# A change to a kernel

A Trainium2 kernel in raw Bass. Each change is traced through the code before it is run; then its result is given, and at the end why.

## The inputs

From the reference program:

~~~python
kernel_name = 'mk_cond_resid_d2_seqx_r2_bf9d70'
~~~

The reference program's inputs, by name, type and shape:

~~~text
x: float32 [2, 2048, 512]
cond_1024: float32 [2, 512]
L0_cond_W_f: float32 [512, 512]
L0_cond_b_f: float32 [512]
L0_cond_W_i: float32 [512, 512]
L0_cond_b_i: float32 [512]
L0_cond_W_h: float32 [512, 512]
L0_cond_b_h: float32 [512]
L1_cond_Wx: float32 [512, 2048]
L1_cond_Wh: float32 [512, 2048]
L1_cond_b: float32 [2048]
~~~

## The kernel

This version passes the check below. Parts that the changes do not touch are left out, as marked.

~~~python
from contextlib import ExitStack
import concourse.bass as bass
from concourse import mybir
F32 = mybir.dt.float32
F16 = mybir.dt.float16
BF16 = mybir.dt.bfloat16
I32 = mybir.dt.int32
ALU = mybir.AluOpType
ACT = mybir.ActivationFunctionType
AX = mybir.AxisListType
RMAX = bass.bass_isa.ReduceOp.max
P = 128
BATCH, SEQ, D = 2, 2048, 512
NK = D // P
GATES = 4
NMG = NK * GATES
EPS = 1e-8
TC = 512
NTC = SEQ // TC
NW = 3
TILES = SEQ // P
XSLOTS = 8
CHUNK = 256
NCHUNK = SEQ // CHUNK
HALF = 4
BLOCK = 2 * HALF
NBLOCK = CHUNK // BLOCK
XW_STEP = GATES * BATCH
XW_PART = CHUNK * XW_STEP
XW_PAD = HALF * XW_STEP
NPART = 3
N_VEC = NW * NK + NMG + BATCH * NK
H_SCALE = 4096.0
G_COLS = 2 * BATCH
CELL, OUT = 0, 1
CLASS_GATES = ((0, 1, 3), (2,))
CLASS_COLS = (3 * G_COLS, G_COLS)
PE_ORDER = [(0, 0, CELL), (0, 0, OUT), (0, 2, CELL), (0, 2, OUT), (0, 1, CELL), (0, 1, OUT),
# ... lines 39 to 43 left out
DVE_ORDER = [("sum", 0), ("sum", 1), ("sum_o", 0), ("mul", 0), ("sum_o", 1), ("cell", 0), ("mul", 1),
# ... lines 45 to 47 left out
ACT_ORDER = [("cand", 0), ("sig", 0), ("cand", 1), ("sig", 1), ("sig_o", 0), ("sig_o", 1), ("tanh", 0),
             ("cand", 2), ("sig", 2), ("tanh", 1), ("sig_o", 2), ("cand", 3), ("sig", 3), ("tanh", 2),
             ("sig_o", 3), ("tanh", 3)]
CLASSES = [(m, c) for m in range(NK) for c in (CELL, OUT)]
LAST = {mc: max(i for i, (_, *to) in enumerate(PE_ORDER) if tuple(to) == mc) for mc in CLASSES}
PE_DONE = sorted(CLASSES, key=LAST.get)
SUM_OF = {CELL: "sum", OUT: "sum_o"}
def build(nc, x, cond, w_f, b_f, w_i, b_i, w_h, b_h, wx, wh, b1, out):
    ctx = ExitStack()
    with ctx:
        def sb(name, shape, dt):
            return ctx.enter_context(nc.sbuf_tensor(name, shape, dt))
        def sem(name):
            return ctx.enter_context(nc.semaphore(name))
        xT = sb("xT", [P, NK, BATCH, SEQ], F32)
# ... lines 63 to 68 left out
        rows8 = sb("rows8", [P, NK, D], F32)
        identf = sb("identf", [P, P], F32)
        identb = sb("identb", [P, P], BF16)
        vec_rows = sb("vec_rows", [N_VEC, P], F32)
        vecT = sb("vecT", [P, N_VEC], F32)
        bias1_scaled = sb("bias1_scaled", [P, GATES, NK], F32)
        scales = sb("scales", [P, 8], F32)
        h0_gates = sb("h0_gates", [P, NMG, BATCH], F32)
        biasT = vecT[:, 0:NW * NK].rearrange("p (w k) -> p w k", w=NW)
        bias1T = vecT[:, NW * NK:NW * NK + NMG].rearrange("p (g m) -> p g m", g=GATES)
        h0T = vecT[:, NW * NK + NMG:N_VEC].rearrange("p (b k) -> p b k", b=BATCH)
        wT = work[:, 0:NK * NW * D].rearrange("p (k w h) -> p k w h", k=NK, w=NW)
        ret = work[:, 6144:8192]
        new_info = work[:, 8192:10240]
        scaling = work[:, 10240:12288]
        hidden = wh_parts[:, :].bitcast(F32).rearrange("p (k t) -> p k t", k=NK)
        forget = small8[:, 0:2 * TC].rearrange("p (n t) -> p n t", n=2)
        inp = small8[:, 2 * TC:4 * TC].rearrange("p (n t) -> p n t", n=2)
        gate_sum, recip = pair_a[:, 0, :], pair_a[:, 1, :]
        forget_norm, input_norm = pair_b[:, 0, :], pair_b[:, 1, :]
        prefix = rows8[:, :, :].rearrange("p a b -> p (a b)")
        wh_f32 = wx_sb
        whp = wh_parts[:, :].rearrange("p (k n s j) -> p k n s j", k=NK, n=NMG, s=2)
        xw = work[:, :].bitcast(BF16)[:, 0:NK * NPART * (XW_PART + XW_PAD)]\
            .rearrange("p (m s c) -> p m s c", m=NK, s=NPART)
        hist = small8[:, :].rearrange("p (k b t) -> p k b t", k=NK, b=BATCH)
        h_parts = sb("h_parts", [P, 2, NK, G_COLS], F16)
        xs = sb("xs", [P, NK, NPART, XW_PAD], BF16)
# ... lines 97 to 102 left out
        ps = ctx.enter_context(nc.psum_tensor("ps", [P, 2, NK, 512], F32))
# ... lines 104 to 108 left out
        wh_in = sem("wh_in")
        wx_in = [sem(f"wx_in{k}") for k in range(NK)]
        vec_turned = sem("vec_turned")
        vec_ready = sem("vec_ready")
# ... lines 113 to 115 left out
        l0_products = sem("l0_products")
        l0_gates = sem("l0_gates")
        l0_recip = sem("l0_recip")
        l0_forget = sem("l0_forget")
        l0_ret = sem("l0_ret")
        l0_info = sem("l0_info")
        l0_step = sem("l0_step")
        l0_x1 = sem("l0_x1")
        wh_max = sem("wh_max")
        wh_max_all = sem("wh_max_all")
        scale_step = sem("scale_step")
        scales_ready = sem("scales_ready")
        wh_high = sem("wh_high")
        wh_low = sem("wh_low")
        h0_product = sem("h0_product")
        h0_ready = sem("h0_ready")
        state_zero = sem("state_zero")
        xw_product = sem("xw_product")
        xw_full = sem("xw_full")
        xw_step = sem("xw_step")
        xw_ready = sem("xw_ready")
        xs_first = sem("xs_first")
        pool_passed = sem("pool_passed")
        pe_passed = sem("pe_passed")
        y_ready = sem("y_ready")
        y_turned = sem("y_turned")
        y_rows = sem("y_rows")
        out_done = sem("out_done")
# ... lines 144 to 149 left out
        def place(t):
            return (t % BLOCK) // HALF, t % HALF
        def wait_gates(eng, t, m, c):
            s, i = place(t)
            eng.wait_ge(pe_gates[s], i * len(CLASSES) + PE_DONE.index((m, c)) + 1)
        def wait_act(eng, t, *instructions):
            s, i = place(t)
            eng.wait_ge(act_done[s], i * n_act + max(ACT_ORDER.index(x) for x in instructions) + 1)
        def wait_dve(eng, t, *instructions):
            s, i = place(t)
            eng.wait_ge(dve_done[s], i * n_dve + max(DVE_ORDER.index(x) for x in instructions) + 1)
        block = ctx.enter_context(nc.Block())
        @block.sync
        def _(sp):
            w_stage = wh_parts[:, :].bitcast(F32)[:, 0:NW * NK * D].rearrange("p (w c d) -> p w c d", w=NW, c=NK)
            for w, src in enumerate((w_f, w_i, w_h)):
                sp.dma_start(w_stage[:, w], src.rearrange("(c p) d -> p c d", p=P)).then_inc(w_in[w], 16)
            for n in range(BATCH * TILES // 4):
                b, q = divmod(n, TILES // 4)
                if n >= XSLOTS // 4:
                    sp.wait_ge(turned, NW * NK + 4 * (n - XSLOTS // 4 + 1))
                sp.dma_start(x_slots(work, n), x[b, q * 4 * P:(q + 1) * 4 * P, :]
                             .rearrange("(j p) d -> p j d", p=P)).then_inc(x_in[n], 16)
            sp.dma_start(wh_f32[:, :, :], wh.rearrange("(k p) n -> p k n", p=P)).then_inc(wh_in, 16)
            sp.wait_ge(h0_product, 1)
            for k in range(NK):
                sp.wait_ge(wh_low, k + 1)
                sp.dma_start(wx_sb[:, k, :], wx[k * P:(k + 1) * P, :]).then_inc(wx_in[k], 16)
            with sp.Fori(0, NCHUNK) as c:
                for q in range(4):
                    b, j = divmod(q, 2)
                    sp.wait_ge(y_rows, c * 4 + (q + 1) + 1)
                    sp.dma_start(out[b, bass.ds(c * CHUNK + j * P, P), :], rows8[:, q, :]).then_inc(out_done, 16)
            sp.wait_ge(out_done, NCHUNK * 4 * 16 + 16)
        @block.gpsimd
        def _(pool):
            for counted in (l0_ret, l0_forget, l0_info, l0_x1, y_turned, y_rows):
                pool.sem_inc(counted, 1)
            pool.sem_inc(out_done, 16)
            pool.memset(identf[:, :], 0.0).then_inc(consts, 1)
            pool.memset(identb[:, :], 0.0).then_inc(consts, 1)
            pool.wait_ge(consts, 2)
            for ident in (identf, identb):
                pool.affine_select(out=ident[:, :], in_=ident[:, :], compare_op=ALU.not_equal, fill=1.0,
                                   base=0, pattern=[[-1, P]], channel_multiplier=1).then_inc(consts, 1)
            pool.wait_ge(wh_max, 1)
            pool.partition_all_reduce(scales[:, 1:2], scales[:, 0:1], P, RMAX).then_inc(wh_max_all, 1)
            with pool.Fori(0, BATCH) as b:
                for n in range(NK * NTC):
                    pool.wait_ge(l0_recip, b * (NK * NTC) + (n + 1))
                    pool.wait_ge(l0_ret, b * (NK * NTC) + n + 1)
                    pool.tensor_tensor(forget_norm, forget[:, n % 2, :], recip, ALU.mult).then_inc(l0_forget, 1)
            with pool.Fori(0, NCHUNK) as c:
                pool.wait_ge(xw_ready, c * NMG + NMG)
                pool.sem_inc(pool_passed, 1)
                pool.tensor_copy(xs[:, :, :, :], xw[:, :, :, 0:XW_PAD]).then_inc(xs_first, 1)
                pool.wait_ge(y_turned, c * 4 + 1)
                pool.sem_inc(pool_passed, 1)
                with pool.Fori(0, NBLOCK) as blk:
                    for s in range(2):
                        pool.wait_ge(xs_added[s], 1)
                        pool.tensor_copy(xs[:, :, :, :], xw[:, :, :, bass.ds(blk * (2 * XW_PAD) + (1 + s) * XW_PAD, XW_PAD)])\
                            .then_inc(pool_done[s], 1)
                        wait_dve(pool, s * HALF + HALF - 1, *(("h", m) for m in range(NK)))
                        pool.tensor_copy(hist[:, :, :, bass.ds(blk * BLOCK + s * HALF, HALF)],
                                         h_half[:, s]).then_inc(pool_done[s], 1)
        @block.scalar
        def _(act):
# ... lines 218 to 229 left out
            with act.Fori(0, BATCH) as b:
                for n in range(NK * NTC):
                    m, q = divmod(n, NTC)
                    act.wait_ge(l0_products, b * (NK * NTC) + (n + 1))
                    if n >= 2:
                        act.wait_ge(l0_forget, b * (NK * NTC) + (n - 1) + 1)
                        act.wait_ge(l0_info, b * (NK * NTC) + (n - 1) + 1)
                    else:
                        act.wait_ge(l0_forget, b * (NK * NTC) + 1)
                        act.wait_ge(l0_info, b * (NK * NTC) + 1)
                    act.activation(forget[:, n % 2, :], ps[:, n % 2, 0, :], ACT.Sigmoid, bias=biasT[:, 0, m:m + 1])
                    act.activation(inp[:, n % 2, :], ps[:, n % 2, 1, :], ACT.Sigmoid, bias=biasT[:, 1, m:m + 1])\
                        .then_inc(l0_gates, 1)
                    act.wait_ge(l0_forget, b * (NK * NTC) + (n + 1) + 1)
                    if q == 0:
                        act.wait_ge(l0_x1, b * NK + m + 1)
                    act.activation(ret[:, q * TC:(q + 1) * TC], forget_norm, ACT.Copy, bias=EPS).then_inc(l0_ret, 1)
            act.wait_ge(scales_ready, 1)
            act.wait_ge(xw_step, BATCH * NK)
            for k in range(NK):
                act.activation(whp[:, k, :, 0, :],
                               wh_f32[:, k, :].rearrange("p (n j) -> p n j", n=NMG),
                               ACT.Copy, scale=scales[:, 4:5]).then_inc(wh_high, 1)
            act.wait_ge(h0_product, 1)
            act.activation(h0_gates[:, :, :], ps[:, 0, 0, 0:NMG * BATCH].rearrange("p (n b) -> p n b", b=BATCH),
                           ACT.Copy, scale=scales[:, 5:6]).then_inc(h0_ready, 1)
            unscale = act.alloc_register("unscale")
            act.reg_load(unscale, scales[0:1, 6:7].bitcast(I32))
            act.wait_ge(state_zero, 2)
            with act.Fori(0, NCHUNK) as c:
                for n in range(NMG):
                    act.wait_ge(xw_product, c * NMG + (n + 1))
                    if n >= 2:
                        act.wait_ge(xw_ready, c * NMG + (n - 1))
                    act.activation(pair_a[:, n % 2, :], ps[:, 1, n % 4, :], ACT.Identity,
                                   bias=bias1_scaled[:, n % GATES, n // GATES:n // GATES + 1], scale=scales[:, 5:6]).then_inc(xw_full, 1)
                with act.Fori(0, NBLOCK) as blk:
                    for t in range(BLOCK):
                        done = act_done[place(t)[0]]
# ... lines 269 to 281 left out
                            else:
                                wait_dve(act, t, ("cell", m))
                                act.activation(tanh_c[:, m, :], gc[:, m, 8:10], ACT.Tanh).then_inc(done, 1)
                act.wait_ge(out_done, c * (4 * 16) + 16)
                for q in range(4):
                    act.wait_ge(y_turned, c * 4 + (q + 1) + 1)
                    act.activation(rows8[:, q, :], ps[:, 0, q, :], ACT.Copy).then_inc(y_rows, 1)
        @block.vector
        def _(dve):
            for n in range(0, NW * NK + BATCH * TILES, 2):
                dve.wait_ge(turned, n + 1)
                dve.tensor_copy(turned_to(wT, xT, n), ps8[:, n % 8, :].rearrange("p (k t) -> p k t", k=NK))\
                    .then_inc(stored_dve, 1)
            dve.wait_ge(wh_in, 16)
            dve.tensor_reduce(scales[:, 0:1], wh_f32[:, :, :], axis=AX.XY, op=ALU.max,
                              apply_absolute_value=True).then_inc(wh_max, 1)
            dve.wait_ge(wh_max_all, 1)
            dve.tensor_scalar(scales[:, 2:3], scales[:, 1:2], 2.0 ** -46, 2.0 ** 100, ALU.max, ALU.min)\
                .then_inc(scale_step, 1)
            dve.wait_ge(scale_step, 1)
            dve.tensor_single_scalar(scales[:, 2:3].bitcast(I32), scales[:, 2:3].bitcast(I32), 0x7F800000,
                                     ALU.bitwise_and).then_inc(scale_step, 1)
            dve.wait_ge(scale_step, 2)
            dve.reciprocal(scales[:, 3:4], scales[:, 2:3]).then_inc(scale_step, 1)
# ... lines 306 to 312 left out
            dve.tensor_scalar(scales[:, 5:6], scales[:, 3:4], 2.0 ** 14 * H_SCALE, None, ALU.mult)\
                .then_inc(scale_step, 1)
            dve.tensor_scalar(scales[:, 6:7], scales[:, 2:3], 2.0 ** -14 / H_SCALE, None, ALU.mult)\
                .then_inc(scale_step, 1)
            dve.wait_ge(vec_ready, 1)
            dve.wait_ge(scale_step, 8)
            dve.tensor_scalar(bias1_scaled[:, :, :], bias1T, scales[:, 5:6], None, ALU.mult).then_inc(scales_ready, 1)
            per_tile, per_unit = 3, 4
            per_row = NK * (NTC * per_tile + per_unit)
            with dve.Fori(0, BATCH) as b:
                for m in range(NK):
                    first = m * (NTC * per_tile + per_unit)
                    for q in range(NTC):
                        n = m * NTC + q
                        base = first + q * per_tile
                        dve.wait_ge(l0_gates, b * (NK * NTC) + (n + 1))
                        dve.scalar_tensor_tensor(gate_sum, forget[:, n % 2, :], EPS, inp[:, n % 2, :],
                                                 ALU.add, ALU.add).then_inc(l0_step, 1)
                        dve.wait_ge(l0_step, b * per_row + (base + 1))
                        dve.wait_ge(l0_forget, b * (NK * NTC) + n + 1)
                        dve.reciprocal(recip, gate_sum).then_inc(l0_recip, 1)
                        dve.wait_ge(l0_recip, b * (NK * NTC) + (n + 1))
                        dve.tensor_tensor(input_norm, inp[:, n % 2, :], recip, ALU.mult).then_inc(l0_step, 1)
                        dve.wait_ge(l0_step, b * per_row + (base + 2))
                        dve.scalar_tensor_tensor(new_info[:, q * TC:(q + 1) * TC], ps[:, n % 2, 2, :],
                                                 biasT[:, 2, m:m + 1], input_norm, ALU.add, ALU.mult)\
                            .then_inc(l0_info, 1)
                        dve.engine_nop().then_inc(l0_step, 1)
                    base = first + NTC * per_tile
                    dve.wait_ge(l0_ret, b * (NK * NTC) + (m + 1) * NTC + 1)
                    dve.tensor_tensor_scan(scaling[:, ::-1], ret[:, ::-1], ret[:, ::-1], 1.0,
                                           ALU.mult, ALU.bypass).then_inc(l0_step, 1)
                    dve.tensor_tensor_scan(prefix, ret, ret, h0T[:, bass.ds(b, 1), m],
                                           ALU.mult, ALU.bypass).then_inc(l0_step, 1)
                    dve.wait_ge(l0_step, b * per_row + (base + 1))
                    dve.wait_ge(l0_info, b * (NK * NTC) + (m + 1) * NTC + 1)
                    dve.tensor_tensor(scaling, scaling, new_info, ALU.mult).then_inc(l0_step, 1)
                    dve.wait_ge(l0_step, b * per_row + (base + 3))
                    dve.tensor_tensor_scan(hidden[:, m, :], scaling, scaling, 0.0, ALU.add, ALU.bypass)\
                        .then_inc(l0_step, 1)
                    dve.wait_ge(l0_step, b * per_row + (base + 4))
                    dve.tensor_tensor(hidden[:, m, :], hidden[:, m, :], prefix, ALU.add).then_inc(l0_x1, 1)
                dve.wait_ge(l0_products, b * (NK * NTC) + NK * NTC)
                dve.wait_ge(l0_x1, b * NK + NK + 1)
                for m in range(NK):
                    dve.tensor_tensor(xT[:, m, bass.ds(b, 1), :].rearrange("p b t -> p (b t)"),
                                      xT[:, m, bass.ds(b, 1), :].rearrange("p b t -> p (b t)"),
                                      hidden[:, m, :], ALU.add).then_inc(xw_step, 1)
            for k in range(NK):
                dve.wait_ge(wh_high, k + 1)
                dve.scalar_tensor_tensor(whp[:, k, :, 1, :],
                                         wh_f32[:, k, :].rearrange("p (n j) -> p n j", n=NMG),
                                         scales[:, 4:5],
                                         whp[:, k, :, 0, :],
                                         ALU.mult, ALU.subtract).then_inc(wh_low, 1)
            dve.memset(h_parts[:, :, :, :], 0.0).then_inc(state_zero, 1)
            dve.memset(gc[:, :, :], 0.0).then_inc(state_zero, 1)
            dve.memset(xw[:, :, :, XW_PART:XW_PART + XW_PAD], 0.0).then_inc(scale_step, 1)
            dve.memset(scrap[:, 0:1], 0.0).then_inc(pe_gates[1], HALF * len(CLASSES))
            dve.memset(scrap[:, 1:2], 0.0).then_inc(act_done[1], HALF * n_act)
            dve.memset(scrap[:, 2:3], 0.0).then_inc(xs_added[1], 1)
            dve.memset(scrap[:, 3:4], 0.0).then_inc(pool_done[1], 2)
            dve.memset(scrap[:, 4:5], 0.0).then_inc(dve_done[1], HALF * n_dve)
            dve.wait_ge(h0_ready, 1)
            with dve.Fori(0, NCHUNK) as c:
                for n in range(NMG):
                    m, g = divmod(n, GATES)
                    full = pair_a[:, n % 2, :]
                    rest = pair_b[:, n % 2, :]
                    steps = BATCH * NK + c * (NMG * 4) + n * 4
                    def part(i):
                        at = (CLASS_GATES[CELL] + CLASS_GATES[OUT]).index(g)
                        return xw[:, m, i, 0:XW_PART].rearrange("p (t g b) -> p g b t", g=GATES, b=BATCH)[:, at]
                    def bt(ap):
                        return ap.rearrange("p (b t) -> p b t", b=BATCH)
                    dve.wait_ge(xw_full, c * NMG + (n + 1))
                    dve.tensor_tensor(bt(full)[:, :, 0], bt(full)[:, :, 0], h0_gates[:, n, :], ALU.add)\
                        .then_inc(xw_step, 1)
                    dve.wait_ge(xw_step, steps + 1)
                    dve.tensor_copy(part(0), bt(full)).then_inc(xw_step, 1)
                    dve.wait_ge(xw_step, steps + 2)
                    dve.tensor_tensor(bt(rest), bt(full), part(0), ALU.subtract).then_inc(xw_step, 1)
                    dve.wait_ge(xw_step, steps + 3)
                    dve.tensor_copy(part(1), bt(rest)).then_inc(xw_step, 1)
                    dve.wait_ge(xw_step, steps + 4)
                    dve.tensor_tensor(part(2), bt(rest), part(1), ALU.subtract).then_inc(xw_ready, 1)
                dve.memset(h0_gates[:, :, :], 0.0).then_inc(scale_step, 1)
                with dve.Fori(0, NBLOCK) as blk:
                    for t in range(BLOCK):
                        s, i = place(t)
# ... lines 403 to 445 left out
        def _(pe):
# ... lines 447 to 473 left out
            with pe.Fori(0, BATCH) as b:
                for n in range(NK * NTC):
# ... lines 476 to 480 left out
                    for w in range(NW):
                        for k in range(NK):
                            ins = pe.matmul(ps[:, n % 2, w, :], wT[:, k, w, m * P:(m + 1) * P],
                                            xT[:, k, bass.ds(b, 1), q * TC:(q + 1) * TC].rearrange("p b t -> p (b t)"),
                                            start=(k == 0), stop=(k == NK - 1))
                    ins.then_inc(l0_products, 1)
            pe.wait_ge(l0_info, BATCH * NK * NTC + 1)
            pe.wait_ge(wh_in, 16)
            for n in range(NMG):
                m, g = divmod(n, GATES)
                for k in range(NK):
                    ins = pe.matmul(ps[:, 0, 0, n * BATCH:(n + 1) * BATCH],
                                    wh_f32[:, k, g * D + m * P:g * D + (m + 1) * P], h0T[:, :, k],
                                    start=(k == 0), stop=(k == NK - 1))
            ins.then_inc(h0_product, 1)
            pe.wait_ge(wh_low, NK)
            pe.wait_ge(xw_step, BATCH * NK)
            pe.wait_ge(h0_ready, 1)
            pe.wait_ge(state_zero, 2)
            def add_inputs(m, cls):
                into = ps[:, cls, m, 0:HALF * CLASS_COLS[cls]]\
                    .rearrange("p (t g q b) -> p t g q b", t=HALF, q=2, b=BATCH)[:, :, :, 0, :]
                for i in range(NPART):
                    src = xs[:, m, i, :].rearrange("p (t g b) -> p t g b", g=GATES, b=BATCH)
                    src = src[:, :, 0:3, :] if cls == CELL else src[:, :, 3:4, :]
                    ins = pe.matmul(into, identb[:, :], src, start=(i == 0), stop=True, skip_group_check=True)
                return ins
            for k in range(NK):
                pe.wait_ge(wx_in[k], 16)
            with pe.Fori(0, NCHUNK) as c:
                wait_dve(pe, -1, DVE_ORDER[-1])
                for n in range(NMG):
                    m, g = divmod(n, GATES)
                    if n >= 4:
                        pe.wait_ge(xw_full, c * NMG + (n - 3))
                    for k in range(NK):
                        ins = pe.matmul(ps[:, 1, n % 4, :], wx_sb[:, k, g * D + m * P:g * D + (m + 1) * P],
                                        xT[:, k, :, bass.ds(c * CHUNK, CHUNK)],
                                        start=(k == 0), stop=(k == NK - 1))
                    ins.then_inc(xw_product, 1)
                pe.wait_ge(xw_full, c * NMG + NMG)
                pe.wait_ge(y_rows, c * 4 + 1)
                pe.wait_ge(xs_first, c + 1)
                pe.sem_inc(pe_passed, 1)
                with pe.Fori(0, NBLOCK) as blk:
                    for t in range(BLOCK):
                        s, i = place(t)
                        seen_k, seen_mc = set(), set()
                        for at, (k, m, cls) in enumerate(PE_ORDER):
# ... lines 530 to 547 left out
                                                    skip_group_check=True)
                            if at == LAST[m, cls]:
                                ins.then_inc(pe_gates[s], 1)
                pe.wait_ge(y_ready, c + 1)
                for q in range(4):
                    b, j = divmod(q, 2)
                    for k in range(NK):
                        ins = pe.transpose(ps[:, 0, q, k * P:(k + 1) * P], hist[:, k, b, j * P:(j + 1) * P],
                                           identf[:, :])
                    ins.then_inc(y_turned, 1)
def x_slots(work, n):
    at = NK * NW * D + (n % (XSLOTS // 4)) * 4 * D
    return work[:, at:at + 4 * D].rearrange("p (j d) -> p j d", j=4)
def turned_to(wT, xT, n):
    if n < NW * NK:
        w, h = divmod(n, NK)
        return wT[:, :, w, h * P:(h + 1) * P]
    b, j = divmod(n - NW * NK, TILES)
    return xT[:, :, b, j * P:(j + 1) * P]
_INS = ['x', 'cond_1024', 'L0_cond_W_f', 'L0_cond_b_f', 'L0_cond_W_i', 'L0_cond_b_i', 'L0_cond_W_h', 'L0_cond_b_h',
        'L1_cond_Wx', 'L1_cond_Wh', 'L1_cond_b']
def kernel(**inputs):
# ... lines 570 to 575 left out
    for name in _INS:
        a = _np.ascontiguousarray(inputs[name])
        arrays[f"in_{name}_dram"] = a
        args.append(nc.dram_tensor(f"in_{name}_dram", a.shape, _mybir.dt.from_np(a.dtype), kind="ExternalInput").ap())
    y = nc.dram_tensor("out_dram", (BATCH, SEQ, D), _mybir.dt.float32, kind="ExternalOutput").ap()
# ... lines 581 to 584 left out
~~~

## The check

Each version is built for the chip and then run in the instruction-level simulator with its race detector on. The run must end, and the outputs must be finite and agree with the reference within bounds. A version can fail by a data race, a semaphore race, a deadlock, NaN or inf, wrong values, a read of memory that it has not written, or a refusal by the build. The simulator fills memory that was never written with NaN and refuses most reads of bytes that still belong to an earlier tile.

## Change 1, to the kernel above

~~~diff
--- before.py
+++ after.py
@@ -22,7 +22,7 @@
 XSLOTS = 8
 CHUNK = 256
 NCHUNK = SEQ // CHUNK
-HALF = 4
+HALF = 8
 BLOCK = 2 * HALF
 NBLOCK = CHUNK // BLOCK
 XW_STEP = GATES * BATCH
@@ -30,6 +30,8 @@
 XW_PAD = HALF * XW_STEP
 NPART = 3
 N_VEC = NW * NK + NMG + BATCH * NK
+TURN_AT = 7
+OUT_FIRST = 5 * 16
 H_SCALE = 4096.0
 G_COLS = 2 * BATCH
 CELL, OUT = 0, 1
@@ -73,7 +75,9 @@
         vecT = sb("vecT", [P, N_VEC], F32)
         bias1_scaled = sb("bias1_scaled", [P, GATES, NK], F32)
         scales = sb("scales", [P, 8], F32)
-        h0_gates = sb("h0_gates", [P, NMG, BATCH], F32)
+        h0_gates = sb("h0_gates", [P, GATES, NK, BATCH], F32)
+        h0_parts = sb("h0_parts", [P, NK, NPART, BATCH], BF16)
+        h0_rest = sb("h0_rest", [P, BATCH, NK], F32)
         biasT = vecT[:, 0:NW * NK].rearrange("p (w k) -> p w k", w=NW)
         bias1T = vecT[:, NW * NK:NW * NK + NMG].rearrange("p (g m) -> p g m", g=GATES)
         h0T = vecT[:, NW * NK + NMG:N_VEC].rearrange("p (b k) -> p b k", b=BATCH)
@@ -86,7 +90,7 @@
         inp = small8[:, 2 * TC:4 * TC].rearrange("p (n t) -> p n t", n=2)
         gate_sum, recip = pair_a[:, 0, :], pair_a[:, 1, :]
         forget_norm, input_norm = pair_b[:, 0, :], pair_b[:, 1, :]
-        prefix = rows8[:, :, :].rearrange("p a b -> p (a b)")
+        summed = rows8[:, :, :].rearrange("p a b -> p (a b)")
         wh_f32 = wx_sb
         whp = wh_parts[:, :].rearrange("p (k n s j) -> p k n s j", k=NK, n=NMG, s=2)
         xw = work[:, :].bitcast(BF16)[:, 0:NK * NPART * (XW_PART + XW_PAD)]\
@@ -120,8 +124,13 @@
         l0_ret = sem("l0_ret")
         l0_info = sem("l0_info")
         l0_step = sem("l0_step")
-        l0_x1 = sem("l0_x1")
+        l0_scaling = sem("l0_scaling")
+        l0_summed = sem("l0_summed")
+        l0_hidden = sem("l0_hidden")
+        x1_ready = sem("x1_ready")
         wh_max = sem("wh_max")
+        wh_max_run = sem("wh_max_run")
+        h0_step = sem("h0_step")
         wh_max_all = sem("wh_max_all")
         scale_step = sem("scale_step")
         scales_ready = sem("scales_ready")
@@ -171,21 +180,20 @@
                 sp.dma_start(x_slots(work, n), x[b, q * 4 * P:(q + 1) * 4 * P, :]
                              .rearrange("(j p) d -> p j d", p=P)).then_inc(x_in[n], 16)
             sp.dma_start(wh_f32[:, :, :], wh.rearrange("(k p) n -> p k n", p=P)).then_inc(wh_in, 16)
-            sp.wait_ge(h0_product, 1)
             for k in range(NK):
                 sp.wait_ge(wh_low, k + 1)
                 sp.dma_start(wx_sb[:, k, :], wx[k * P:(k + 1) * P, :]).then_inc(wx_in[k], 16)
-            with sp.Fori(0, NCHUNK) as c:
+            with sp.Fori(1, NCHUNK + 1) as c:
                 for q in range(4):
                     b, j = divmod(q, 2)
-                    sp.wait_ge(y_rows, c * 4 + (q + 1) + 1)
-                    sp.dma_start(out[b, bass.ds(c * CHUNK + j * P, P), :], rows8[:, q, :]).then_inc(out_done, 16)
-            sp.wait_ge(out_done, NCHUNK * 4 * 16 + 16)
+                    sp.wait_ge(y_rows, c * 4 + (q + 1))
+                    sp.dma_start(out[b, bass.ds((c - 1) * CHUNK + j * P, P), :], rows8[:, q, :]).then_inc(out_done, 16)
+            sp.wait_ge(out_done, OUT_FIRST + NCHUNK * 4 * 16)
         @block.gpsimd
         def _(pool):
-            for counted in (l0_ret, l0_forget, l0_info, l0_x1, y_turned, y_rows):
+            for counted in (l0_ret, l0_info, l0_scaling):
                 pool.sem_inc(counted, 1)
-            pool.sem_inc(out_done, 16)
+            pool.sem_inc(out_done, OUT_FIRST)
             pool.memset(identf[:, :], 0.0).then_inc(consts, 1)
             pool.memset(identb[:, :], 0.0).then_inc(consts, 1)
             pool.wait_ge(consts, 2)
@@ -193,17 +201,17 @@
                 pool.affine_select(out=ident[:, :], in_=ident[:, :], compare_op=ALU.not_equal, fill=1.0,
                                    base=0, pattern=[[-1, P]], channel_multiplier=1).then_inc(consts, 1)
             pool.wait_ge(wh_max, 1)
-            pool.partition_all_reduce(scales[:, 1:2], scales[:, 0:1], P, RMAX).then_inc(wh_max_all, 1)
+            pool.partition_all_reduce(scales[:, 2:3], scales[:, 7:8], P, RMAX).then_inc(wh_max_all, 1)
             with pool.Fori(0, BATCH) as b:
-                for n in range(NK * NTC):
-                    pool.wait_ge(l0_recip, b * (NK * NTC) + (n + 1))
-                    pool.wait_ge(l0_ret, b * (NK * NTC) + n + 1)
-                    pool.tensor_tensor(forget_norm, forget[:, n % 2, :], recip, ALU.mult).then_inc(l0_forget, 1)
+                for m in range(NK):
+                    pool.wait_ge(l0_summed, b * NK + (m + 1))
+                    pool.tensor_tensor(hidden[:, m, :], hidden[:, m, :], summed, ALU.add).then_inc(l0_hidden, 1)
             with pool.Fori(0, NCHUNK) as c:
-                pool.wait_ge(xw_ready, c * NMG + NMG)
-                pool.sem_inc(pool_passed, 1)
-                pool.tensor_copy(xs[:, :, :, :], xw[:, :, :, 0:XW_PAD]).then_inc(xs_first, 1)
-                pool.wait_ge(y_turned, c * 4 + 1)
+                for m in range(NK):
+                    pool.wait_ge(xw_ready, c * NMG + (m + 1) * GATES)
+                    pool.sem_inc(pool_passed, 1)
+                    pool.tensor_copy(xs[:, m, :, :], xw[:, m, :, 0:XW_PAD]).then_inc(xs_first, 1)
+                pool.wait_ge(y_turned, c * 4 + 4)
                 pool.sem_inc(pool_passed, 1)
                 with pool.Fori(0, NBLOCK) as blk:
                     for s in range(2):
@@ -232,37 +240,40 @@
                     m, q = divmod(n, NTC)
                     act.wait_ge(l0_products, b * (NK * NTC) + (n + 1))
                     if n >= 2:
-                        act.wait_ge(l0_forget, b * (NK * NTC) + (n - 1) + 1)
                         act.wait_ge(l0_info, b * (NK * NTC) + (n - 1) + 1)
                     else:
-                        act.wait_ge(l0_forget, b * (NK * NTC) + 1)
                         act.wait_ge(l0_info, b * (NK * NTC) + 1)
                     act.activation(forget[:, n % 2, :], ps[:, n % 2, 0, :], ACT.Sigmoid, bias=biasT[:, 0, m:m + 1])
                     act.activation(inp[:, n % 2, :], ps[:, n % 2, 1, :], ACT.Sigmoid, bias=biasT[:, 1, m:m + 1])\
                         .then_inc(l0_gates, 1)
-                    act.wait_ge(l0_forget, b * (NK * NTC) + (n + 1) + 1)
+                    act.wait_ge(l0_forget, b * (NK * NTC) + (n + 1))
                     if q == 0:
-                        act.wait_ge(l0_x1, b * NK + m + 1)
+                        act.wait_ge(l0_scaling, b * NK + m + 1)
                     act.activation(ret[:, q * TC:(q + 1) * TC], forget_norm, ACT.Copy, bias=EPS).then_inc(l0_ret, 1)
             act.wait_ge(scales_ready, 1)
-            act.wait_ge(xw_step, BATCH * NK)
             for k in range(NK):
+                act.wait_ge(x1_ready, NK + k + 1)
                 act.activation(whp[:, k, :, 0, :],
                                wh_f32[:, k, :].rearrange("p (n j) -> p n j", n=NMG),
                                ACT.Copy, scale=scales[:, 4:5]).then_inc(wh_high, 1)
-            act.wait_ge(h0_product, 1)
-            act.activation(h0_gates[:, :, :], ps[:, 0, 0, 0:NMG * BATCH].rearrange("p (n b) -> p n b", b=BATCH),
-                           ACT.Copy, scale=scales[:, 5:6]).then_inc(h0_ready, 1)
             unscale = act.alloc_register("unscale")
             act.reg_load(unscale, scales[0:1, 6:7].bitcast(I32))
             act.wait_ge(state_zero, 2)
+            def copy_rows(counted, last_stored):
+                act.wait_ge(out_done, last_stored)
+                for q in range(4):
+                    act.wait_ge(y_turned, counted + (q + 1))
+                    act.activation(rows8[:, q, :], ps[:, 0, q, :], ACT.Copy).then_inc(y_rows, 1)
             with act.Fori(0, NCHUNK) as c:
                 for n in range(NMG):
                     act.wait_ge(xw_product, c * NMG + (n + 1))
                     if n >= 2:
                         act.wait_ge(xw_ready, c * NMG + (n - 1))
                     act.activation(pair_a[:, n % 2, :], ps[:, 1, n % 4, :], ACT.Identity,
-                                   bias=bias1_scaled[:, n % GATES, n // GATES:n // GATES + 1], scale=scales[:, 5:6]).then_inc(xw_full, 1)
+                                   bias=bias1_scaled[:, n % GATES, n // GATES:n // GATES + 1],
+                                   scale=scales[:, 5:6]).then_inc(xw_full, 1)
+                    if n == TURN_AT + 2:
+                        copy_rows(c * 4, c * (4 * 16) + 16)
                 with act.Fori(0, NBLOCK) as blk:
                     for t in range(BLOCK):
                         done = act_done[place(t)[0]]
@@ -282,21 +293,75 @@
                             else:
                                 wait_dve(act, t, ("cell", m))
                                 act.activation(tanh_c[:, m, :], gc[:, m, 8:10], ACT.Tanh).then_inc(done, 1)
-                act.wait_ge(out_done, c * (4 * 16) + 16)
-                for q in range(4):
-                    act.wait_ge(y_turned, c * 4 + (q + 1) + 1)
-                    act.activation(rows8[:, q, :], ps[:, 0, q, :], ACT.Copy).then_inc(y_rows, 1)
+            copy_rows(NCHUNK * 4, NCHUNK * 4 * 16 + 16)
         @block.vector
         def _(dve):
             for n in range(0, NW * NK + BATCH * TILES, 2):
                 dve.wait_ge(turned, n + 1)
                 dve.tensor_copy(turned_to(wT, xT, n), ps8[:, n % 8, :].rearrange("p (k t) -> p k t", k=NK))\
                     .then_inc(stored_dve, 1)
+            dve.wait_ge(vec_ready, 1)
+            h0_part = [h0_parts[:, :, i, :].rearrange("p k b -> p b k") for i in range(NPART)]
+            dve.tensor_copy(h0_part[0], h0T).then_inc(h0_step, 1)
+            dve.wait_ge(h0_step, 1)
+            dve.tensor_tensor(h0_rest[:, :, :], h0T, h0_part[0], ALU.subtract).then_inc(h0_step, 1)
+            dve.wait_ge(h0_step, 2)
+            dve.tensor_copy(h0_part[1], h0_rest[:, :, :]).then_inc(h0_step, 1)
+            dve.wait_ge(h0_step, 3)
+            dve.tensor_tensor(h0_part[2], h0_rest[:, :, :], h0_part[1], ALU.subtract).then_inc(h0_step, 1)
+            per_tile, per_unit = 3, 3
+            per_row = NK * (NTC * per_tile + per_unit)
             dve.wait_ge(wh_in, 16)
-            dve.tensor_reduce(scales[:, 0:1], wh_f32[:, :, :], axis=AX.XY, op=ALU.max,
-                              apply_absolute_value=True).then_inc(wh_max, 1)
+            with dve.Fori(0, BATCH) as b:
+                dve.tensor_reduce(scales[:, bass.ds(b, 1)], wh_f32[:, bass.ds(b * (NK // 2), NK // 2), :],
+                                  axis=AX.XY, op=ALU.max, apply_absolute_value=True).then_inc(wh_max_run, 1)
+                for m in range(NK):
+                    first = m * (NTC * per_tile + per_unit)
+                    for q in range(NTC):
+                        n = m * NTC + q
+                        at = slice(q * TC, (q + 1) * TC)
+                        base = first + q * per_tile
+                        dve.wait_ge(l0_gates, b * (NK * NTC) + (n + 1))
+                        dve.scalar_tensor_tensor(gate_sum, forget[:, n % 2, :], EPS, inp[:, n % 2, :],
+                                                 ALU.add, ALU.add).then_inc(l0_step, 1)
+                        dve.wait_ge(l0_step, b * per_row + (base + 1))
+                        dve.reciprocal(recip, gate_sum).then_inc(l0_recip, 1)
+                        dve.wait_ge(l0_recip, b * (NK * NTC) + (n + 1))
+                        dve.wait_ge(l0_ret, b * (NK * NTC) + n + 1)
+                        dve.tensor_tensor(forget_norm, forget[:, n % 2, :], recip, ALU.mult).then_inc(l0_forget, 1)
+                        dve.tensor_tensor(input_norm, inp[:, n % 2, :], recip, ALU.mult).then_inc(l0_step, 1)
+                        dve.wait_ge(l0_step, b * per_row + (base + 2))
+                        dve.scalar_tensor_tensor(new_info[:, at], ps[:, n % 2, 2, :],
+                                                 biasT[:, 2, m:m + 1], input_norm, ALU.add, ALU.mult)\
+                            .then_inc(l0_info, 1)
+                        dve.wait_ge(l0_ret, b * (NK * NTC) + (n + 1) + 1)
+                        if q:
+                            dve.wait_ge(l0_step, b * per_row + base)
+                        before = hidden[:, m, q * TC - 1:q * TC] if q else h0T[:, bass.ds(b, 1), m]
+                        dve.tensor_tensor_scan(hidden[:, m, at], ret[:, at], ret[:, at], before,
+                                               ALU.mult, ALU.bypass).then_inc(l0_step, 1)
+                    base = first + NTC * per_tile
+                    dve.tensor_tensor_scan(scaling[:, ::-1], ret[:, ::-1], ret[:, ::-1], 1.0,
+                                           ALU.mult, ALU.bypass).then_inc(l0_scaling, 1)
+                    dve.wait_ge(l0_scaling, b * NK + (m + 1) + 1)
+                    dve.wait_ge(l0_info, b * (NK * NTC) + (m + 1) * NTC + 1)
+                    dve.tensor_tensor(scaling, scaling, new_info, ALU.mult).then_inc(l0_step, 1)
+                    dve.wait_ge(l0_step, b * per_row + (base + 1))
+                    if m:
+                        dve.wait_ge(l0_hidden, b * NK + m)
+                    dve.tensor_tensor_scan(summed, scaling, scaling, 0.0, ALU.add, ALU.bypass)\
+                        .then_inc(l0_summed, 1)
+                    dve.engine_nop().then_inc(l0_step, 2)
+                dve.wait_ge(l0_products, b * (NK * NTC) + NK * NTC)
+                for m in range(NK):
+                    dve.wait_ge(l0_hidden, b * NK + m + 1)
+                    dve.tensor_tensor(xT[:, m, bass.ds(b, 1), :].rearrange("p b t -> p (b t)"),
+                                      xT[:, m, bass.ds(b, 1), :].rearrange("p b t -> p (b t)"),
+                                      hidden[:, m, :], ALU.add).then_inc(x1_ready, 1)
+            dve.wait_ge(wh_max_run, BATCH)
+            dve.tensor_reduce(scales[:, 7:8], scales[:, 0:2], axis=AX.X, op=ALU.max).then_inc(wh_max, 1)
             dve.wait_ge(wh_max_all, 1)
-            dve.tensor_scalar(scales[:, 2:3], scales[:, 1:2], 2.0 ** -46, 2.0 ** 100, ALU.max, ALU.min)\
+            dve.tensor_scalar(scales[:, 2:3], scales[:, 2:3], 2.0 ** -46, 2.0 ** 100, ALU.max, ALU.min)\
                 .then_inc(scale_step, 1)
             dve.wait_ge(scale_step, 1)
             dve.tensor_single_scalar(scales[:, 2:3].bitcast(I32), scales[:, 2:3].bitcast(I32), 0x7F800000,
@@ -314,50 +379,8 @@
                 .then_inc(scale_step, 1)
             dve.tensor_scalar(scales[:, 6:7], scales[:, 2:3], 2.0 ** -14 / H_SCALE, None, ALU.mult)\
                 .then_inc(scale_step, 1)
-            dve.wait_ge(vec_ready, 1)
             dve.wait_ge(scale_step, 8)
             dve.tensor_scalar(bias1_scaled[:, :, :], bias1T, scales[:, 5:6], None, ALU.mult).then_inc(scales_ready, 1)
-            per_tile, per_unit = 3, 4
-            per_row = NK * (NTC * per_tile + per_unit)
-            with dve.Fori(0, BATCH) as b:
-                for m in range(NK):
-                    first = m * (NTC * per_tile + per_unit)
-                    for q in range(NTC):
-                        n = m * NTC + q
-                        base = first + q * per_tile
-                        dve.wait_ge(l0_gates, b * (NK * NTC) + (n + 1))
-                        dve.scalar_tensor_tensor(gate_sum, forget[:, n % 2, :], EPS, inp[:, n % 2, :],
-                                                 ALU.add, ALU.add).then_inc(l0_step, 1)
-                        dve.wait_ge(l0_step, b * per_row + (base + 1))
-                        dve.wait_ge(l0_forget, b * (NK * NTC) + n + 1)
-                        dve.reciprocal(recip, gate_sum).then_inc(l0_recip, 1)
-                        dve.wait_ge(l0_recip, b * (NK * NTC) + (n + 1))
-                        dve.tensor_tensor(input_norm, inp[:, n % 2, :], recip, ALU.mult).then_inc(l0_step, 1)
-                        dve.wait_ge(l0_step, b * per_row + (base + 2))
-                        dve.scalar_tensor_tensor(new_info[:, q * TC:(q + 1) * TC], ps[:, n % 2, 2, :],
-                                                 biasT[:, 2, m:m + 1], input_norm, ALU.add, ALU.mult)\
-                            .then_inc(l0_info, 1)
-                        dve.engine_nop().then_inc(l0_step, 1)
-                    base = first + NTC * per_tile
-                    dve.wait_ge(l0_ret, b * (NK * NTC) + (m + 1) * NTC + 1)
-                    dve.tensor_tensor_scan(scaling[:, ::-1], ret[:, ::-1], ret[:, ::-1], 1.0,
-                                           ALU.mult, ALU.bypass).then_inc(l0_step, 1)
-                    dve.tensor_tensor_scan(prefix, ret, ret, h0T[:, bass.ds(b, 1), m],
-                                           ALU.mult, ALU.bypass).then_inc(l0_step, 1)
-                    dve.wait_ge(l0_step, b * per_row + (base + 1))
-                    dve.wait_ge(l0_info, b * (NK * NTC) + (m + 1) * NTC + 1)
-                    dve.tensor_tensor(scaling, scaling, new_info, ALU.mult).then_inc(l0_step, 1)
-                    dve.wait_ge(l0_step, b * per_row + (base + 3))
-                    dve.tensor_tensor_scan(hidden[:, m, :], scaling, scaling, 0.0, ALU.add, ALU.bypass)\
-                        .then_inc(l0_step, 1)
-                    dve.wait_ge(l0_step, b * per_row + (base + 4))
-                    dve.tensor_tensor(hidden[:, m, :], hidden[:, m, :], prefix, ALU.add).then_inc(l0_x1, 1)
-                dve.wait_ge(l0_products, b * (NK * NTC) + NK * NTC)
-                dve.wait_ge(l0_x1, b * NK + NK + 1)
-                for m in range(NK):
-                    dve.tensor_tensor(xT[:, m, bass.ds(b, 1), :].rearrange("p b t -> p (b t)"),
-                                      xT[:, m, bass.ds(b, 1), :].rearrange("p b t -> p (b t)"),
-                                      hidden[:, m, :], ALU.add).then_inc(xw_step, 1)
             for k in range(NK):
                 dve.wait_ge(wh_high, k + 1)
                 dve.scalar_tensor_tensor(whp[:, k, :, 1, :],
@@ -367,26 +390,34 @@
                                          ALU.mult, ALU.subtract).then_inc(wh_low, 1)
             dve.memset(h_parts[:, :, :, :], 0.0).then_inc(state_zero, 1)
             dve.memset(gc[:, :, :], 0.0).then_inc(state_zero, 1)
+            dve.memset(hist[:, :, :, :], 0.0).then_inc(y_ready, 1)
             dve.memset(xw[:, :, :, XW_PART:XW_PART + XW_PAD], 0.0).then_inc(scale_step, 1)
             dve.memset(scrap[:, 0:1], 0.0).then_inc(pe_gates[1], HALF * len(CLASSES))
             dve.memset(scrap[:, 1:2], 0.0).then_inc(act_done[1], HALF * n_act)
             dve.memset(scrap[:, 2:3], 0.0).then_inc(xs_added[1], 1)
             dve.memset(scrap[:, 3:4], 0.0).then_inc(pool_done[1], 2)
             dve.memset(scrap[:, 4:5], 0.0).then_inc(dve_done[1], HALF * n_dve)
+            dve.wait_ge(h0_product, 1)
+            dve.tensor_reduce(h0_gates[:, :, :, :], ps[:, 0, 0, 0:NMG * NPART * BATCH]
+                              .rearrange("p (g m i b) -> p g m b i", g=GATES, m=NK, i=NPART),
+                              axis=AX.X, op=ALU.add).then_inc(h0_step, 1)
+            dve.wait_ge(h0_step, 5)
+            dve.tensor_scalar(h0_gates[:, :, :, :], h0_gates[:, :, :, :], H_SCALE, None, ALU.mult)\
+               .then_inc(h0_ready, 1)
             dve.wait_ge(h0_ready, 1)
             with dve.Fori(0, NCHUNK) as c:
                 for n in range(NMG):
                     m, g = divmod(n, GATES)
                     full = pair_a[:, n % 2, :]
                     rest = pair_b[:, n % 2, :]
-                    steps = BATCH * NK + c * (NMG * 4) + n * 4
+                    steps = c * (NMG * 4) + n * 4
                     def part(i):
                         at = (CLASS_GATES[CELL] + CLASS_GATES[OUT]).index(g)
                         return xw[:, m, i, 0:XW_PART].rearrange("p (t g b) -> p g b t", g=GATES, b=BATCH)[:, at]
                     def bt(ap):
                         return ap.rearrange("p (b t) -> p b t", b=BATCH)
                     dve.wait_ge(xw_full, c * NMG + (n + 1))
-                    dve.tensor_tensor(bt(full)[:, :, 0], bt(full)[:, :, 0], h0_gates[:, n, :], ALU.add)\
+                    dve.tensor_tensor(bt(full)[:, :, 0], bt(full)[:, :, 0], h0_gates[:, g, m, :], ALU.add)\
                         .then_inc(xw_step, 1)
                     dve.wait_ge(xw_step, steps + 1)
                     dve.tensor_copy(part(0), bt(full)).then_inc(xw_step, 1)
@@ -396,7 +427,7 @@
                     dve.tensor_copy(part(1), bt(rest)).then_inc(xw_step, 1)
                     dve.wait_ge(xw_step, steps + 4)
                     dve.tensor_tensor(part(2), bt(rest), part(1), ALU.subtract).then_inc(xw_ready, 1)
-                dve.memset(h0_gates[:, :, :], 0.0).then_inc(scale_step, 1)
+                dve.memset(h0_gates[:, :, :, :], 0.0).then_inc(scale_step, 1)
                 with dve.Fori(0, NBLOCK) as blk:
                     for t in range(BLOCK):
                         s, i = place(t)
@@ -485,17 +516,17 @@
                                             start=(k == 0), stop=(k == NK - 1))
                     ins.then_inc(l0_products, 1)
             pe.wait_ge(l0_info, BATCH * NK * NTC + 1)
-            pe.wait_ge(wh_in, 16)
+            pe.wait_ge(h0_step, 4)
             for n in range(NMG):
-                m, g = divmod(n, GATES)
+                into = ps[:, 0, 0, n * NPART * BATCH:(n + 1) * NPART * BATCH]
                 for k in range(NK):
-                    ins = pe.matmul(ps[:, 0, 0, n * BATCH:(n + 1) * BATCH],
-                                    wh_f32[:, k, g * D + m * P:g * D + (m + 1) * P], h0T[:, :, k],
-                                    start=(k == 0), stop=(k == NK - 1))
+                    if n == 0:
+                        pe.wait_ge(wh_low, k + 1)
+                    for part in range(2):
+                        ins = pe.matmul(into, whp[:, k, n, part, :], h0_parts[:, k, :, :],
+                                        start=(k == 0 and part == 0), stop=(k == NK - 1 and part == 1))
             ins.then_inc(h0_product, 1)
-            pe.wait_ge(wh_low, NK)
-            pe.wait_ge(xw_step, BATCH * NK)
-            pe.wait_ge(h0_ready, 1)
+            pe.wait_ge(x1_ready, BATCH * NK)
             pe.wait_ge(state_zero, 2)
             def add_inputs(m, cls):
                 into = ps[:, cls, m, 0:HALF * CLASS_COLS[cls]]\
@@ -505,22 +536,34 @@
                     src = src[:, :, 0:3, :] if cls == CELL else src[:, :, 3:4, :]
                     ins = pe.matmul(into, identb[:, :], src, start=(i == 0), stop=True, skip_group_check=True)
                 return ins
+            def turn_rows(made):
+                pe.wait_ge(y_ready, made)
+                for q in range(4):
+                    b, j = divmod(q, 2)
+                    for k in range(NK):
+                        ins = pe.transpose(ps[:, 0, q, k * P:(k + 1) * P], hist[:, k, b, j * P:(j + 1) * P],
+                                           identf[:, :])
+                    ins.then_inc(y_turned, 1)
             for k in range(NK):
                 pe.wait_ge(wx_in[k], 16)
+            pe.wait_ge(h0_ready, 1)
             with pe.Fori(0, NCHUNK) as c:
-                wait_dve(pe, -1, DVE_ORDER[-1])
                 for n in range(NMG):
                     m, g = divmod(n, GATES)
                     if n >= 4:
                         pe.wait_ge(xw_full, c * NMG + (n - 3))
+                    else:
+                        wait_dve(pe, -1, ("sum_o", n))
                     for k in range(NK):
                         ins = pe.matmul(ps[:, 1, n % 4, :], wx_sb[:, k, g * D + m * P:g * D + (m + 1) * P],
                                         xT[:, k, :, bass.ds(c * CHUNK, CHUNK)],
                                         start=(k == 0), stop=(k == NK - 1))
                     ins.then_inc(xw_product, 1)
+                    if n == TURN_AT:
+                        turn_rows(c + 1)
                 pe.wait_ge(xw_full, c * NMG + NMG)
-                pe.wait_ge(y_rows, c * 4 + 1)
-                pe.wait_ge(xs_first, c + 1)
+                pe.wait_ge(y_rows, c * 4 + 4)
+                pe.wait_ge(xs_first, c * NK + NK)
                 pe.sem_inc(pe_passed, 1)
                 with pe.Fori(0, NBLOCK) as blk:
                     for t in range(BLOCK):
@@ -548,13 +591,7 @@
                                                     skip_group_check=True)
                             if at == LAST[m, cls]:
                                 ins.then_inc(pe_gates[s], 1)
-                pe.wait_ge(y_ready, c + 1)
-                for q in range(4):
-                    b, j = divmod(q, 2)
-                    for k in range(NK):
-                        ins = pe.transpose(ps[:, 0, q, k * P:(k + 1) * P], hist[:, k, b, j * P:(j + 1) * P],
-                                           identf[:, :])
-                    ins.then_inc(y_turned, 1)
+            turn_rows(NCHUNK + 1)
 def x_slots(work, n):
     at = NK * NW * D + (n % (XSLOTS // 4)) * 4 * D
     return work[:, at:at + 4 * D].rearrange("p (j d) -> p j d", j=4)
~~~

### Trace

1. The hunks, in order.
 - Constants: `HALF` 4→8, so BLOCK is 16, NBLOCK is 16 and XW_PAD is 64. `TURN_AT` and `OUT_FIRST` (80) are new.
 - Buffers: `h0_gates` is reshaped, `h0_parts` and `h0_rest` are new, and `summed` replaces `prefix` on rows8.
 - Semaphores: `l0_x1` goes. `l0_scaling`, `l0_summed`, `l0_hidden`, `x1_ready`, `wh_max_run` and `h0_step` come.
 - SP: the wait on `h0_product` goes, and the output loop runs from 1 to 8.
 - Pool: priming changes, the all-reduce moves to scales columns 7→2, the L0 loop now adds `summed` to `hidden`, and `xs` is filled per m.
 - ACT: waits in L0, the `x1_ready` wait, and `copy_rows` inside the chunk at n == 9.
 - DVE: h0 split, L0 moved before the final `wh_max` reduce, `hist` memset, `h0_gates` reduced from PSUM.
 - PE: h0 product from `whp`, and `turn_rows` at n == 7 plus once after the loop.

2. `HALF` and PSUM. One bank takes HALF * 12 = 96 fp32 columns for CELL and 32 for OUT, below 512. `place(-1)` gives (1, 7), so `wait_dve(pe, -1, ("sum_o", n))` asks for the last step of half 1. The memset of `scrap[:, 4:5]` primes `dve_done[1]` with HALF * n_dve, which meets it for c = 0. `xw` needs 4*3*2112 = 25344 bf16 elements. The size of `work` stands in a left-out line, so nothing is concluded there.

3. SP and the output rows. Can a DMA take the zero rows of chunk 0? ACT raises `y_rows` to 4 in c = 0. SP's first wait, c = 1 and q = 0, is `y_rows` ≥ 5, which only the second set meets. Reuse of rows8: ACT at c = 2 waits for `out_done` ≥ 2*64+16 = 144 = 80 + 64, that is, all four DMAs of the first round. The final `copy_rows(32, 528)` waits for 80 + 7*64 = 528. SP's last wait is 80 + 512 = 592, and `y_rows` ends at 36, which is what c = 8, q = 3 needs. These counts agree.

4. The wx load. Without the `h0_product` wait, does it overwrite something still read? PE no longer reads `wh_f32`. The high part precedes the low part through `wh_high`, and `sp.wait_ge(wh_low, k + 1)` orders the load after both. Safe.

5. DVE's L0 counters. Per tile: gate_sum gives base+1, input_norm base+2, scan base+3. `if q: dve.wait_ge(l0_step, b * per_row + base)` therefore covers the preceding scan whose last column is `before`. After four tiles base = first+12, the multiply gives base+1, and the nop adds 2, so per_unit = 3 holds. `l0_ret` is primed by 1: writing `forget_norm` needs n earlier copies, and the scan needs n+2 in the primed count, which is this tile's copy. ACT's `l0_scaling` ≥ m+1 means m earlier scaling scans, issued after the hidden scans on a FIFO queue. The counters close among DVE and ACT.

6. Pool's part in L0. Pool's printed order after the identity setup is:
 `pool.wait_ge(wh_max, 1)`
 `pool.partition_all_reduce(scales[:, 2:3], scales[:, 7:8], P, RMAX)`
 and only then the loop with `pool.wait_ge(l0_summed, b * NK + (m + 1))` and the add that ends in `.then_inc(l0_hidden, 1)`.
 So no `l0_hidden` increment can come before `wh_max` reaches 1.

7. Who increments `wh_max`? Before the change, DVE's full `tensor_reduce` did so ahead of its L0 loop. Now the reduce inside `dve.Fori(0, BATCH)` increments `wh_max_run`. `wh_max` is raised by `dve.tensor_reduce(scales[:, 7:8], scales[:, 0:2], ...)`, which stands after that loop and after `dve.wait_ge(wh_max_run, BATCH)`. Does the DVE loop need Pool before it ends?

8. Run by hand, b = 0.
 - m = 0: four tiles run with ACT and PE. `l0_ret`, `l0_info` and `l0_scaling` carry Pool's priming, done at its start. The scaling multiply gives l0_step 13. `if m` is false, so `summed` is scanned and `l0_summed` becomes 1.
 - Pool stands at `wh_max` ≥ 1 with `wh_max` = 0, and does not reach its wait on `l0_summed`.
 - m = 1: four more tiles, scaling and multiply. Then `dve.wait_ge(l0_hidden, b * NK + m)` asks for `l0_hidden` ≥ 1. It is 0.
 DVE waits for Pool's add, while Pool waits for DVE's reduce after the loop.

9. Could another increment open either wait? The priming list is `(l0_ret, l0_info, l0_scaling)`, so neither semaphore is primed. `l0_hidden` is a new name, and the diff's only increment of it is Pool's add. The printed lines show one increment of `wh_max`. The left-out ACT, DVE and PE lines are unchanged, and in the earlier kernel the wait for 1 had DVE's own reduce as its printed producer. Even without the m = 1 wait, `dve.wait_ge(l0_hidden, b * NK + m + 1)` before the x1 adds stands inside the same loop. Pool executes its own stream in order, so it cannot run the loop ahead of the wait. The cycle is independent of timing.

10. The others follow. ACT proceeds until `l0_info` or `l0_scaling` stops. PE stops on its L0 buffers, and SP stays at `wh_low` ≥ 1, since ACT needs `scales_ready`, which comes after `wh_max_all`.

11. Remaining places. The h0 product: `n` indexes `whp` as g*NK + m, matching `"p (g m i b) -> p g m b i"`; 16*6 = 96 columns lie in one bank, and the groups run one after another. Its stationary operand is `whp` and its moving operand `h0_parts` is bf16; the dtype of `wh_parts` is left out (`h_parts` is F16), and the Trainium skill does not say whether such a mix is refused. The scaling fits if column 4 is 2^14 times column 3, a left-out line.

12. `hist` memset gives `y_ready` 1 before the first `turn_rows(1)`, and `pe.wait_ge(h0_ready, 1)` protects bank (0, 0) from the c = 0 transposes. `pool_passed` now rises by 5 per chunk; any reader of it is left out. `whp[k]` overlays `hidden[k]`, and ACT's `x1_ready` ≥ NK + k + 1 holds it until the b = 1 add has read that slice.

13. Weighing. The Pool–DVE cycle of steps 6 to 9 is met in the first L0 row at m = 1, on every schedule, well before the chunk loop. A build refusal over operand types or space would come earlier, but no printed line establishes one. The forecast is that the run stops with DVE at `l0_hidden` ≥ 1 and Pool at `wh_max` ≥ 1.

Verdict before the run: it deadlocks (chance of passing: 3 in 100).

### Result

The version deadlocked.

~~~text
DeadlockException: Deadlock detected!
simulate(): machine quiescent with 44 timeline(s) still parked — deadlock:
  core 0 I-1374: parked on SemWait { wait: SyncWait { sync_type: semaphore, id: 132, ant_name: Some("l0_hidden"), wait_mode: sem_ge_reg, wait_value: None, wait_reg: Some("DVE_tmp_1371") }, receive_overhead_ns: 7 }
  core 0 I-142: parked on SemWait { wait: SyncWait { sync_type: semaphore, id: 134, ant_name: Some("wh_max"), wait_mode: sem_ge_imm, wait_value: Some(1), wait_reg: None }, receive_overhead_ns: 35 }
  core 0 I-3412: parked on SemWait { wait: SyncWait { sync_type: semaphore, id: 128, ant_name: Some("l0_info"), wait_mode: sem_ge_reg, wait_value: None, wait_reg: Some("PE_tmp_3409") }, receive_overhead_ns: 29 }
[cut]
~~~

## Trying a fix

Steps 6 to 9 found this fault. I-142 is Pool's wait for `wh_max` at 1; I-1374 is DVE's register wait on `l0_hidden`. The PE wait on `l0_info` follows; the list is cut. Pool's all-reduce must stand after its L0 loop, matching DVE's new order.

~~~diff
--- before.py
+++ after.py
@@ -201,10 +201,10 @@
                 pool.affine_select(out=ident[:, :], in_=ident[:, :], compare_op=ALU.not_equal, fill=1.0,
                                    base=0, pattern=[[-1, P]], channel_multiplier=1).then_inc(consts, 1)
-            pool.wait_ge(wh_max, 1)
-            pool.partition_all_reduce(scales[:, 2:3], scales[:, 7:8], P, RMAX).then_inc(wh_max_all, 1)
             with pool.Fori(0, BATCH) as b:
                 for m in range(NK):
                     pool.wait_ge(l0_summed, b * NK + (m + 1))
                     pool.tensor_tensor(hidden[:, m, :], hidden[:, m, :], summed, ALU.add).then_inc(l0_hidden, 1)
+            pool.wait_ge(wh_max, 1)
+            pool.partition_all_reduce(scales[:, 2:3], scales[:, 7:8], P, RMAX).then_inc(wh_max_all, 1)
             with pool.Fori(0, NCHUNK) as c:
                 for m in range(NK):
~~~

Pool now raises `l0_hidden` for all eight units, DVE leaves its L0 loop and raises `wh_max`, and Pool then raises `wh_max_all`. No count or buffer changes. The risk is what the deadlock hid: the h0 product with `whp` against bf16 `h0_parts`, any readers of `pool_passed` in left-out lines, and the new turn order in the chunk loop. The printed counts there agree, so a pass is likelier than not. Chance of passing: 80 in 100.

The patched version passed the check.

The run confirms that the cycle is gone and that nothing behind it fails the check; the patched version was not run on a chip. The patch cures the fault: Pool serves all eight adds before it waits for `wh_max`. It gives up no part of the change, because the reduce that raises `wh_max` already stands after DVE's L0 loop. It adds no wait, and the printed code shows no other place to mend.

## Why change 1 failed

The deciding rule comes from the code: each engine meets its own waits in order, and here the increment that each wait needs stands behind the other wait. In the kernel before the change the same Pool order was safe, because DVE raised `wh_max` before its L0 loop. A chip would hang too, since the Trainium skill's page "Debugging Trainium Hangs" names an unsatisfiable set of semaphore waits as a cause; it was not run there.

The trace in hindsight. Steps 6 to 9 decided it, and they hold. One side remark is false: step 10 has ACT stopped by `l0_info` or `l0_scaling`. At n = 8 ACT's wait on `l0_info` asks for 8 and the count is 9, and its wait on `l0_scaling` would ask for 3, which is reached. What it cannot pass is `act.wait_ge(l0_forget, b * (NK * NTC) + (n + 1))`, which asks for 9 while DVE stopped after eight tiles. The verdict does not rest on this.

Step 9 leaned on left-out lines for other increments of `wh_max`; the park at value 1 shows that none had met it. Steps 2, 11 and 12 left open the size of `work`, the operand types, `scales[:, 4:5]` and any readers of `pool_passed`. That the program was built and ran settles size and types for the builder. The pass of the patched version shows that the scaling and the new count of `pool_passed` hold in the simulator.

To carry over. When the increment that a wait needs is moved behind a loop on its engine, check where the waiting engine stands in its own stream: if that wait precedes work the loop itself needs, the two engines block each other.
